# A change to a kernel

A Trainium2 kernel in raw Bass. Each change is traced through the code before it is run; then its result is given, and at the end why.

## The inputs

From the reference program:

~~~python
kernel_name = 'mk_seq_postln_d2_jaxref_r8_37ae21'
~~~

The reference program's inputs, by name, type and shape:

~~~text
L0_attn_x: float32 [4, 1024, 128]
L0_attn_t: float32 [512, 128]
L0_ffn_w_shared_in: float32 [128, 256]
L0_ffn_w_shared_out: float32 [128, 128]
L0_ffn_w1_shared: float32 [128, 256]
L0_ffn_w2: float32 [8, 128, 128]
L0_ffn_w_gate: float32 [128, 8]
L0_ffn_gate_bias: float32 [8]
L1_attn_phazor: float32 [128, 2]
L1_attn_phazor_init: float32 [128, 2]
L1_attn_last_conv_re: float32 [128]
L1_attn_last_conv_im: float32 [128]
L1_ffn_w_shared_in: float32 [128, 256]
L1_ffn_w_shared_out: float32 [128, 128]
L1_ffn_w1_shared: float32 [128, 256]
L1_ffn_w2: float32 [8, 128, 128]
L1_ffn_w_gate: float32 [128, 8]
L1_ffn_gate_bias: float32 [8]
~~~

## The kernel

This version passes the check below. Parts that the changes do not touch are left out, as marked.

~~~python
import numpy as np
import concourse.bass as bass
from concourse import mybir
from contextlib import ExitStack
F32 = mybir.dt.float32
ALU = mybir.AluOpType
ACT = mybir.ActivationFunctionType
AX = mybir.AxisListType
ADD, SUB, MUL = ALU.add, ALU.subtract, ALU.mult
P = 128
BATCH, TIME = 4, 1024
TAPS = 512
CHUNKS = TIME // P
WIDE = BATCH * P
HALF = WIDE // 2
GROUP = 512
TILES = GROUP // P
EXPERTS = 8
HALF_EXPERTS = EXPERTS // 2
EPS = 1e-5
# ... lines 21 to 23 left out
ROOT = float(np.sqrt(3.0) / 2)
ROOT_P = float(1.0 / np.sqrt(P))
GROUPS = 2 * BATCH
UNITS = 2 * GROUPS
ROUTES = 2 * BATCH
NT = 2 * TILES
LAST = UNITS - 1
PARTS = 2
PART_AT = [0, TILES - 1, TILES]
LOGITS = NT * EXPERTS
STRIP = 32
# ... lines 35 to 38 left out
def forward_matrices():
    m = np.zeros((BLOCKS, 4, P, P))
    n2, k2 = np.arange(P)[:, None], np.arange(P)[None, :]
    q_scale = {1: -1, 2: -ROOT, 3: -1, 4: -ROOT, 5: -1}
    for k1 in range(1, 6):
        angle = -2 * np.pi * (k1 + 12 * k2) * n2 / FFT
        c, s, q = np.cos(angle), np.sin(angle), q_scale[k1]
        m[k1] = c, -q * s, s, q * c
    j = np.arange(64)[None, :]
    at0, at6 = -2 * np.pi * 12 * j * n2 / FFT, -2 * np.pi * (6 + 12 * j) * n2 / FFT
    c0, s0, c6, s6 = np.cos(at0), np.sin(at0), np.cos(at6), np.sin(at6)
    s0[:, 0] = np.cos(np.pi * n2[:, 0])
    m[0] = np.hstack([c0, s0]), np.hstack([s0, c0]), np.hstack([c6, s6]), np.hstack([s6, c6])
    return m.astype(np.float32)
def inverse_matrices():
    m = np.zeros((BLOCKS, 4, P, P))
    n2, k2 = np.arange(P)[None, :], np.arange(P)[:, None]
    s_scale = {1: 1, 2: ROOT, 3: -1, 4: ROOT, 5: 1}
    for k1 in range(1, 6):
        angle = 2 * np.pi * (k1 + 12 * k2) * n2 / FFT
        c, s, q = np.cos(angle) * 2 / FFT, np.sin(angle) * 2 / FFT, s_scale[k1]
        m[k1] = c, -s, -s * q, -c * q
    j = np.arange(64)[:, None]
    at0, at6 = 2 * np.pi * 12 * j * n2 / FFT, 2 * np.pi * (6 + 12 * j) * n2 / FFT
    c0, s0, c6, s6 = (f(at) * 2 / FFT for at in (at0, at6) for f in (np.cos, np.sin))
    m[0] = np.vstack([c0, -c0]), np.vstack([-s0, -s0]), np.vstack([c6, -c6]), np.vstack([-s6, -s6])
    m[0, 0, 0] /= 2
    m[0, 0, 64] = np.cos(np.pi * n2[0]) / FFT
    return m.astype(np.float32)
LOADED = 14
FWD_PARTS = [(0, 4), (4, 8), (8, LOADED)]
FWD_SLOT = {3: (0, 1, 1, 14), 1: (2, 3, 3, 15), 5: (4, 5, 5, 16), 2: (6, 17, 7, 18), 4: (8, 19, 9, 20), 0: (10, 11, 12, 13)}
INV_SLOT = {3: (0, 1, 14, 0), 1: (2, 3, 3, 15), 5: (4, 5, 5, 16), 2: (6, 7, 17, 18), 4: (8, 9, 19, 20), 0: (10, 11, 12, 13)}
def loaded(matrices, slots):
    m = np.zeros((P, LOADED, P), np.float32)
# ... lines 74 to 78 left out
def constants():
    return {
        "fwd": loaded(forward_matrices(), FWD_SLOT),
        "inv": loaded(inverse_matrices(), INV_SLOT),
        "ident": np.eye(P, dtype=np.float32),
        "rank": np.tile(np.arange(EXPERTS, 0, -1, dtype=np.float32), (P, 1, 1)),
# ... lines 85 to 97 left out
X_PARTS = [(0, 4), (4, 7), (7, 8)]
# ... lines 99 to 102 left out
SUMMED = [2, 4]
# ... lines 104 to 112 left out
BANKS = [5, 3]
# ... lines 114 to 119 left out
def channel_turns():
    order = [(1, 0), (1, 1), (1, 2), (1, 3)]
    for n in range(UNITS):
        for k in NEXT_TURN.get(n, ()):
            order.append((1, k))
        if 0 <= n - 2 < GROUPS:
            order.append((2, n - 2))
        if 0 <= n - 4 < GROUPS:
# ... lines 128 to 132 left out
def build(nc, d, out):
    ctx = ExitStack()
    with ctx:
        def sb(name, shape, dt=F32):
            return ctx.enter_context(nc.sbuf_tensor(name, shape, dt))
        def sem(name):
            return ctx.enter_context(nc.semaphore(name))
# ... lines 140 to 144 left out
        def home(n, first=0, count=TILES):
            return y_at(n % GROUPS // 2, n % 2 * TILES + first, count)
# ... lines 147 to 151 left out
        def tile_at(half, at, other=None):
            area = (first, second)[half][:, 0:10240].rearrange("p (i c) -> p i c", c=HALF)
            return area[:, at] if other is None else area[:, at:other + 1:other - at]
        flat = [blocks(a[:, 0:10240], 40, HALF) for a in (first, second)]
        u = [[[f[2 * k + i] for i in range(2)] for k in range(BLOCKS)] for f in flat]
        FWD_AT = {name: 12 + i for i, name in enumerate((
# ... lines 158 to 172 left out
        h_shared = blocks(first[:, 9216:10240], 2, GROUP)
        drive = [blocks(second[:, i * 1024:1024 + i * 1024], 2, GROUP) for i in range(2)]
# ... lines 175 to 178 left out
        hs = (blocks(third[:, 0:3072], 6, GROUP) + blocks(third[:, 6144:8704], 5, GROUP) + blocks(hs_more[:], 2, GROUP)
# ... lines 180 to 182 left out
        UNITY = {1.0: ident[:], -1.0: filt[:, 0], 0.5: filt[:, 1], -0.5: filt[:, 2]}
        w_sin = [sb(f"w_sin{l}", [P, 2 * P]) for l in range(2)]
        w_rin = [sb(f"w_rin{l}", [P, 2 * P]) for l in range(2)]
        w_out = [sb(f"w_out{l}", [P, 1 + EXPERTS, P]) for l in range(2)]
# ... lines 187 to 190 left out
        xT = [sb(f"xT{k}", [P, GROUP]) for k in range(GROUPS)]
# ... lines 192 to 196 left out
        ssq, ve, rs = ([sb(f"{n}{i}", [P, TILES]) for i in range(2)] for n in ("ssq", "ve", "rs"))
# ... lines 198 to 202 left out
        eps = sb("eps", [P, NT])
        half_neg, half_pos = sb("half_neg", [P, NT]), sb("half_pos", [P, 1])
# ... lines 205 to 211 left out
        factor = [xT[GROUPS - 2][:], xT[GROUPS - 1][:]]
        def table_tmp(j):
            return xT[4][:, 0:1 << j], xT[5][:, 0:1 << j]
        ps = [ctx.enter_context(nc.psum_tensor(f"ps{i}", [P, GROUP], F32)) for i in range(8)]
# ... lines 216 to 218 left out
        idle_rows = xT[GROUPS - 1][:, 0:HALF]
        last_y = [ps[4], ps[5]]
# ... lines 221 to 228 left out
        gates = nc.dram_tensor("gates", (ROUTES, 2 * EXPERTS * TILES, P), F32).ap()
        x_loaded = [[sem(f"x_loaded{h}_{n}") for n in range(len(X_PARTS))] for h in range(2)]
        t_loaded, param_loaded = sem("t_loaded"), sem("param_loaded")
        fwd_loaded = [sem(f"fwd_loaded{i}") for i in range(3)]
        fwd_made, inv_made = sem("fwd_made"), sem("inv_made")
        inv_loaded, const_loaded = sem("inv_loaded"), sem("const_loaded")
        weights_loaded = [sem(f"weights_loaded{l}") for l in range(2)]
        set_up, padded, rows_set = sem("set_up"), sem("padded"), sem("rows_set")
        tab_sums, factored = sem("tab_sums"), sem("factored")
        dve_t, fwd_step = sem("dve_t"), [sem(f"fwd_step{h}") for h in range(2)]
        unity_made, sums_done, sums_kept = sem("unity_made"), sem("sums_done"), sem("sums_kept")
        t_block, x_block, t_kept = sem("t_block"), sem("x_block"), sem("t_kept")
        products, spectra, z_block, z_kept = sem("products"), sem("spectra"), sem("z_block"), sem("z_kept")
        dve_inv, pool_inv = [sem(f"dve_inv{h}") for h in range(2)], sem("pool_inv")
        inv_scaled = sem("inv_scaled")
        pool_col, pool_tab, act_tab = sem("pool_col"), sem("pool_tab"), sem("act_tab")
        dve_ln1, pool_ln1 = sem("dve_ln1"), sem("pool_ln1")
        normed1 = [sem(f"normed1_{k}") for k in range(GROUPS)]
        mean_found, centred = sem("mean_found"), sem("centred")
        ch_ready, ch_copied = sem("ch_ready"), sem("ch_copied")
        logits_done, logits_kept, logits_turned = sem("logits_done"), sem("logits_kept"), sem("logits_turned")
        dve_gate, exp_done = sem("dve_gate"), sem("exp_done")
        gate_turned, gate_copied = sem("gate_turned"), sem("gate_copied")
        gate_written = [sem(f"gate_written{i}") for i in range(2)]
        spread_done = [[sem(f"spread_done{i}_{part}") for part in range(2)] for i in range(2)]
# ... lines 254 to 259 stand in the diff
        stored = sem("stored")
        out_dram = out.rearrange("b (g n p) c -> p b g n c", p=P, g=2)
        def load_x(engine, half, part):
            lo, hi = X_PARTS[part]
            target = xy[:, half, lo:hi].rearrange("p n c -> p (n c)")
            if part == 2:
                target = tile_at(half, FWD_AT["x3"])
            source = d["L0_attn_x"][:, half, lo:hi].rearrange("p n c -> p (n c)")
            engine.dma_start(target, source).then_inc(x_loaded[half][part], 16)
        def load_fwd(engine, part):
            lo, hi = FWD_PARTS[part]
            engine.dma_start(fwd[:, lo:hi], d["fwd"][:, lo:hi]).then_inc(fwd_loaded[part], 16)
        T_KEPT = 2 * (BLOCKS - 1) + 1
        def spectra_after(half, i):
            return 2 * ((BLOCKS - 1) * half + i + 1)
        def x_turn(n):
            return CH_TURN[(1, n) if n < GROUPS else (3, n - GROUPS)] + 1
        SMALL_STEPS = 2 + 4 * (DOUBLINGS - 1) + 6 * SMALL_TABLES
        TABLES = DOUBLINGS - SMALL_TABLES
        block = ctx.enter_context(nc.Block())
        @block.sync
        def _(sp):
            sp.dma_start(t_in, d["L0_attn_t"]).then_inc(t_loaded, 16)
            load_fwd(sp, 0)
            for part in range(len(X_PARTS)):
# ... lines 285 to 292 left out
            for l in range(2):
# ... lines 294 to 296 left out
                sp.dma_start(w_out[l][:, 0], d[name + "w_shared_out"]).then_inc(weights_loaded[l], 16)
                sp.dma_start(w_out[l][:, 1:], d[name + "w2"].rearrange("e h c -> h e c")).then_inc(weights_loaded[l], 16)
# ... lines 299 to 303 left out
            def write_gates(r):
                sp.wait_ge(gate_copied, r + 1)
                batches = ROUTES_OF[r]
                target = gates[batches[0]:batches[-1] + 1].rearrange("r a c -> (r a) c")
                sp.dma_start(target, gateT[r % 2][0:len(batches) * NT * EXPERTS]).then_inc(gate_written[r % 2], 16)
            def spread_part(n, r, g, part):
                first_row = (2 * g + part) * HALF_EXPERTS * TILES
                rows = gates[r, first_row:first_row + HALF_EXPERTS * TILES].rearrange("a c -> (a c)")
                target = wbc[n % 2][:, part * HALF_EXPERTS:(part + 1) * HALF_EXPERTS]
                sp.dma_start(target.rearrange("p e c -> p (e c)"), rows.partition_broadcast(P)).then_inc(
# ... lines 314 to 324 left out
            def store(n):
                sp.wait_ge(normed, n + 1)
                b, g = (n - GROUPS) // 2, n % 2
                sp.dma_start(out_dram[:, b, g], home(n)).then_inc(stored, 16)
# ... lines 329 to 332 left out
            for n in range(UNITS):
# ... lines 334 to 339 left out
                if n - 1 >= GROUPS:
                    store(n - 1)
            sp.wait_ge(normed, LAST + 1)
            sp.dma_start(out_dram[:, BATCH - 1, 1, 0:PART_AT[1]], home(LAST, 0, PART_AT[1])).then_inc(stored, 16)
            sp.wait_ge(stored, 16 * (GROUPS - 1 + PARTS))
        @block.tensor
        def _(pe):
            mm = nc.tensor.matmul
            def filter_block(i):
# ... lines 349 to 352 left out
                for o in range(2):
                    for q in range(2):
                        if k == 0:
                            last_ = mm(t_ps[i % 2][:, (2 * o + q) * P:(2 * o + q + 1) * P], fwd[:, FWD_SLOT[0][2 * q + o], :],
                                       t_u[:, 0, q, :], start=True, stop=True)
                        else:
                            last_ = mm(t_ps[i % 2][:, o * P:(o + 1) * P], fwd[:, FWD_SLOT[k][2 * o + q], :], t_u[:, k, q, :],
                                       start=(q == 0), stop=(q == 1))
                last_.then_inc(t_block, 1)
# ... lines 362 to 372 left out
            def transform_block(half, kind, i, between=None):
                k, turn = ORDER[i], TURNS[half].index((kind, i))
                bank_free(half, turn)
                if kind == "f":
# ... lines 377 to 380 left out
                    matrices, slots, source, done = fwd, FWD_SLOT[k], u[half][k], x_block
                else:
# ... lines 383 to 386 left out
                    matrices, slots, source, done = inv, INV_SLOT[k], spec[half][k], z_block
                for o in range(2):
                    target = banks[half][turn % BANKS[half]][:, o * HALF:(o + 1) * HALF]
                    if k == 0 and kind == "f":
                        last_ = mm(target, matrices[:, slots[2 * o], :], source[o], start=True, stop=True)
                        continue
                    for q in range(2):
                        rows = prod[i % 2][q][:, o * HALF:(o + 1) * HALF] if k == 0 else source[q]
                        last_ = mm(target, matrices[:, slots[2 * o + q], :], rows, start=(q == 0), stop=(q == 1))
                    if o == 0 and between:
                        between()
                last_.then_inc(done, 1)
            def add_rows(k, between=None):
                for o, terms in enumerate(ROW_SUMS[k]):
                    for n, (name, factor_) in enumerate(terms):
                        rows = xy[:, 1, X_ORDER.index(7)] if name == "x7" else tile_at(1, FWD_AT[name])
                        last_ = mm(ps[SUMMED.index(k)][:, o * HALF:(o + 1) * HALF], UNITY[factor_], rows,
# ... lines 404 to 406 left out
                last_.then_inc(sums_done, 1)
            def channels(norm, k):
# ... lines 409 to 411 left out
                elif norm == 2:
                    pe.wait_ge(normed, k + 1)
                else:
                    pe.wait_ge(normed3, k + 1)
                if turn:
                    pe.wait_ge(ch_copied, turn)
                for t in range(TILES):
                    last_ = nc.tensor.transpose(to_ch[:, t * P:(t + 1) * P], home(k, t, 1).rearrange("p t c -> p (t c)"), ident[:])
                last_.then_inc(ch_ready, 1)
            def tokens3(m):
                pe.wait_ge(subbed, m + 1)
                if m:
                    pe.wait_ge(normed3, m)
                for t in range(TILES):
                    last_ = nc.tensor.transpose(to_tok3[:, t * P:(t + 1) * P], zT[m % 2][:, t * P:(t + 1) * P], ident[:])
                last_.then_inc(z_ready, 1)
            def logits(r):
# ... lines 429 to 434 left out
                for j in range(STRIPS):
                    x = xT[2 * (r % BATCH) + j // 2]
                    last_ = mm(r_strips[STRIP * j:STRIP * (j + 1)], w_gate[l][:],
                               x[:, j % 2 * STRIP_TOKENS:(j % 2 + 1) * STRIP_TOKENS], start=True, stop=True)
                last_.then_inc(logits_done, 1)
            def turn_logits(r):
                pe.wait_ge(logits_kept, r + 1)
                for h in range(2):
                    last_ = nc.tensor.transpose(r_turned[r][:, h * P:(h + 1) * P], logit_rows[:, h * P:(h + 1) * P], ident[:])
                last_.then_inc(logits_turned, 1)
# ... lines 445 to 449 left out
            def shared_gate(n):
                l, x = n // GROUPS, xT[n % GROUPS]
# ... lines 452 to 456 left out
                mm(gate_ps[:], w_sin[l][:, 0:P], x[:], start=True, stop=True).then_inc(gate_done, 1)
            def shared_up(n):
                l, x = n // GROUPS, xT[n % GROUPS]
                if n:
                    pe.wait_ge(h_done, 2 * n - 1)
                else:
                    pe.wait_ge(sums_kept, len(SUMMED))
                mm(shared_ps[:], w_sin[l][:, P:2 * P], x[:], start=True, stop=True).then_inc(up_done, 1)
            def hidden_shared(n):
                shared_gate(n)
                shared_up(n)
            def routed_gate(n):
                l, x = n // GROUPS, xT[n % GROUPS]
                pe.wait_ge(silu_done, 2 * n + 1)
                mm(gate_ps[:], w_rin[l][:, 0:P], x[:], start=True, stop=True).then_inc(gate_done, 1)
            def routed_up(n):
                l, x = n // GROUPS, xT[n % GROUPS]
                if n == 0:
                    pe.wait_ge(dve_gate, 4)
                if n == 1:
                    pe.wait_ge(z_kept, 24)
                if n == 2:
                    pe.wait_ge(scaled, EXPERTS)
                if n >= 3:
                    pe.wait_ge(scaled, EXPERTS * n)
                mm(routed_ps(n)[:], w_rin[l][:, P:2 * P], x[:], start=True, stop=True).then_inc(up_done, 1)
# ... lines 483 to 495 stand in the diff
                l = n // GROUPS
                pe.wait_ge(centred, (l + 1) * (1 + EXPERTS))
                if n == 0:
                    pe.wait_ge(z_kept, 24)
                if n >= 2:
                    pe.wait_ge(normed, n - 1)
                if n == 1:
                    pe.wait_ge(z_kept, 24)
                pe.wait_ge(h_done, 2 * n + 1)
                for t in range(TILES):
                    last_ = tile_rows(y_ps[n % 2], n, t)
                    if t == TILES - 1:
                        last_.then_inc(y_ready, 1)
                    for act_between in between.get(t, ()):
                        act_between()
            def last_experts():
                pe.wait_ge(normed, LAST - 1)
                pe.wait_ge(normed3, GROUPS)
# ... lines 514 to 520 stand in the diff
                if 2 <= n + 1 < UNITS:
                    shared_gate(n + 1)
                    if n - 1 in NEXT_TURN:
                        turn_gates(ROUTE_SLOT[n - 2])
                    shared_up(n + 1)
                if n in NEXT_TURN:
                    batch = ROUTES_OF[ROUTE_SLOT[n - 1]][0]
                    channels(1, NEXT_TURN[n][0])
                    hidden_routed(n + 1)
                    channels(1, NEXT_TURN[n][1])
                    between[0].append(lambda: logits(batch))
                    between[0].append(lambda: channels(2, n - 2))
                    between[0].append(lambda: turn_logits(batch))
                else:
                    if 0 <= n - 2 < GROUPS:
                        channels(2, n - 2)
                    if n - 1 in ROUTE_SLOT:
                        turn_logits(ROUTES_OF[ROUTE_SLOT[n - 1]][0])
                    if 2 <= n + 1 < UNITS:
                        hidden_routed(n + 1)
                if 0 <= n - 3 < GROUPS:
                    between[1].append(lambda: tokens3(n - 3))
                if 0 <= n - 4 < GROUPS:
                    between[1].append(lambda: channels(3, n - 4))
                if n - 1 in ROUTE_SLOT and n not in NEXT_TURN:
# ... lines 546 to 551 left out
                if n == LAST:
# ... lines 553 to 555 left out
            def keep_running(count):
                for _ in range(count):
                    mm(to_ch[:, 0:HALF], idle_rows[:, 0:P], idle_rows, start=True, stop=True)
# ... lines 559 to 613 left out
        def _(act):
            run = nc.scalar.activation
            act.dma_start(params[:], d["params"]).then_inc(param_loaded, 16)
            def keep_filter(i):
                k = ORDER[i]
                act.wait_ge(t_block, i + 1)
                if k == 0:
                    run(t_spec[:, 0:4], t_ps[i % 2][:].rearrange("p (a c) -> p a c", a=4), ACT.Copy).then_inc(t_kept, 1)
                    return
                at = 3 * k + 1
                run(t_spec[:, at:at + 2], t_ps[i % 2][:, 0:2 * P].rearrange("p (a c) -> p a c", a=2), ACT.Copy).then_inc(t_kept, 1)
                run(t_spec[:, at + 2], t_ps[i % 2][:, 0:P], ACT.Copy).then_inc(t_kept, 1)
            def make_forward(part):
                act.wait_ge(fwd_loaded[part], 16)
                if part == 0:
                    run(fwd[:, 14:16], fwd[:, 0:3:2], ACT.Copy, scale=-1.0).then_inc(fwd_made, 1)
                if part == 1:
                    run(fwd[:, 16], fwd[:, 4], ACT.Copy, scale=-1.0).then_inc(fwd_made, 1)
                    run(fwd[:, 17], fwd[:, 7], ACT.Copy, scale=ROOT).then_inc(fwd_made, 1)
                    run(fwd[:, 18], fwd[:, 6], ACT.Copy, scale=-ROOT).then_inc(fwd_made, 1)
                if part == 2:
                    run(fwd[:, 19], fwd[:, 9], ACT.Copy, scale=ROOT).then_inc(fwd_made, 1)
                    run(fwd[:, 20], fwd[:, 8], ACT.Copy, scale=-ROOT).then_inc(fwd_made, 1)
            def make_inverse():
                act.wait_ge(inv_loaded, 16)
                run(inv[:, 14], inv[:, 1], ACT.Copy, scale=-1.0).then_inc(inv_made, 1)
                run(inv[:, 15:17], inv[:, 2:5:2], ACT.Copy, scale=-1.0).then_inc(inv_made, 1)
                run(inv[:, 17:20:2], inv[:, 7:10:2], ACT.Copy, scale=ROOT).then_inc(inv_made, 1)
                run(inv[:, 18:21:2], inv[:, 6:9:2], ACT.Copy, scale=-ROOT).then_inc(inv_made, 1)
            def keep_inverse(half, i):
                bank = banks[half][TURNS[half].index(("i", i)) % BANKS[half]]
                act.wait_ge(z_block, 6 * half + i + 1)
                for o in range(2):
                    run(u[half][ORDER[i]][o], bank[:, o * HALF:(o + 1) * HALF], ACT.Copy).then_inc(z_kept, 1)
            def scale_differences():
                act.wait_ge(dve_inv[1], after(INV, "rm"))
                rows = tile_at(1, INV_AT["rm"], INV_AT["sm"])
                run(rows, rows, ACT.Copy, scale=ROOT).then_inc(inv_scaled, 1)
            def halve_sums():
                act.wait_ge(dve_inv[1], after(INV, "m"))
                run(tile_at(1, INV_AT["ph"], INV_AT["mh"]), tile_at(1, INV_AT["p"], INV_AT["m"]), ACT.Copy, scale=0.5).then_inc(
                    inv_scaled, 1)
            def keep_sums(k):
                n = SUMMED.index(k)
                act.wait_ge(sums_done, n + 1)
                run(tile_at(1, 2 * k, 2 * k + 1), ps[n][:].rearrange("p (i c) -> p i c", i=2), ACT.Copy).then_inc(sums_kept, 1)
            def centre_weights(l):
                act.wait_ge(weights_loaded[l], 16 * (5 + STRIPS))
                for e in range(1 + EXPERTS):
                    run(junk[e], w_out[l][:, e], ACT.Copy, scale=-1.0 / P, accum_out=w_mean[l][:, e:e + 1]).then_inc(mean_found, 1)
                for e in range(1 + EXPERTS):
                    act.wait_ge(mean_found, l * (1 + EXPERTS) + e + 1)
                    run(w_out[l][:, e], w_out[l][:, e], ACT.Identity, bias=w_mean[l][:, e:e + 1]).then_inc(centred, 1)
            def normalise1(k):
                b, g = k // 2, k % 2
                act.wait_ge(pool_ln1, (ln1_piece(k) + 1) * 2)
                for t in range(TILES):
                    chunk = g * TILES + t
                    last_ = run(y_chunk(b, chunk), y_chunk(b, chunk), ACT.Identity,
                                bias=sh1[:, b, chunk:chunk + 1], scale=rs1[:, b, chunk:chunk + 1])
                last_.then_inc(normed1[k], 1)
            def copy_channels(norm, k):
                turn = CH_TURN[(norm, k)]
                act.wait_ge(ch_ready, turn + 1)
                if norm == 2:
                    if k >= 4:
                        act.wait_ge(driven, 2 * (k - 3))
                    target = x2T[k % 4]
                else:
                    if norm == 1 and k == 4:
                        act.wait_ge(tab_sums, 2 * TABLES)
                    if norm == 1 and k == GROUPS - 2:
                        act.wait_ge(factored, 4)
                    target = xT[k][:]
                run(target, to_ch[:], ACT.Copy).then_inc(ch_copied, 1)
# ... lines 689 to 700 left out
                act.wait_ge(dve_gate, gate_steps(r) + 2 * count)
                run(expo[:, 0:count * NT], shifted[:, 0:count * NT], ACT.Exp).then_inc(exp_done, 1)
            def copy_gates(r):
                act.wait_ge(gate_turned, r + 1)
                if r >= 2:
                    act.wait_ge(gate_written[r % 2], 16 * (r // 2))
                rows = len(ROUTES_OF[r]) * NT * EXPERTS
                run(gateT[r % 2][0:rows], r_gateT[0:rows], ACT.Copy).then_inc(gate_copied, 1)
            def tile(n, t):
                return home(n, t, 1).rearrange("p t c -> p (t c)")
            def squares(n):
                act.wait_ge(summed, n + 1)
                if n >= 2:
                    act.wait_ge(pool_ve, n - 1)
                for t in range(TILES):
                    last_ = run(tile(n, t), y_ps[n % 2][:, t * P:(t + 1) * P], ACT.Square, scale=ROOT_P,
                                accum_out=ssq[n % 2][:, t:t + 1])
                last_.then_inc(squared, 1)
            def normalise(n):
                act.wait_ge(pool_rs, n + 1)
                for t in range(TILES):
                    last_ = run(tile(n, t), y_ps[n % 2][:, t * P:(t + 1) * P], ACT.Copy, scale=rs[n % 2][:, t:t + 1])
                last_.then_inc(normed, 1)
            def last_squares(part):
# ... lines 725 to 739 stand in the diff
                    act.wait_ge(pool_rs3, 2 * (m - 1))
                for t in range(TILES):
                    run(tile(m, t), to_tok3[:, t * P:(t + 1) * P], ACT.Copy, scale=-1.0 / P,
                        accum_out=nm3[m % 2][:, t:t + 1]).then_inc(meant3, 1)
                for t in range(TILES):
                    act.wait_ge(meant3, m * TILES + t + 1)
                    last_ = run(tile(m, t), to_tok3[:, t * P:(t + 1) * P], ACT.Square, bias=nm3[m % 2][:, t:t + 1],
                                accum_out=ssq3[m % 2][:, t:t + 1])
                last_.then_inc(squared3, 1)
            def normalise3(m):
                act.wait_ge(pool_rs3, 2 * (m + 1))
                for t in range(TILES):
                    last_ = run(tile(m, t), to_tok3[:, t * P:(t + 1) * P], ACT.Identity,
                                bias=sh3[m % 2][:, t:t + 1], scale=rs3[m % 2][:, t:t + 1])
                last_.then_inc(normed3, 1)
            def table_products(j):
                n, re, im, tmp = 1 << j, powers[:, j, 0:1], powers[:, j, 1:2], table_tmp(j)
                act.wait_ge(pool_tab, SMALL_STEPS)
                if j > SMALL_TABLES:
                    act.wait_ge(tab_sums, 2 * (j - SMALL_TABLES))
                run(cosT[:, n:2 * n], cosT[:, 0:n], ACT.Copy, scale=re).then_inc(act_tab, 1)
                run(tmp[0], sinT[:, 0:n], ACT.Copy, scale=im).then_inc(act_tab, 1)
                run(sinT[:, n:2 * n], sinT[:, 0:n], ACT.Copy, scale=re).then_inc(act_tab, 1)
                run(tmp[1], cosT[:, 0:n], ACT.Copy, scale=im).then_inc(act_tab, 1)
            def factor_products(half):
                at = slice(half * GROUP, (half + 1) * GROUP)
# ... lines 766 to 771 left out
                run(in_re[:, at], cosT[:, at], ACT.Copy, scale=phazor_init[:, 0:1]).then_inc(act_tab, 1)
                run(factor[0], sinT[:, at], ACT.Copy, scale=phazor_init[:, 1:2]).then_inc(act_tab, 1)
                run(in_im[:, at], cosT[:, at], ACT.Copy, scale=phazor_init[:, 1:2]).then_inc(act_tab, 1)
                run(factor[1], sinT[:, at], ACT.Copy, scale=phazor_init[:, 0:1]).then_inc(act_tab, 1)
            def slot(n):
# ... lines 777 to 782 left out
                else:
# ... lines 784 to 789 left out
                    if 0 <= n - 2 < GROUPS:
# ... lines 791 to 797 left out
                if 0 <= n - 4 < GROUPS:
# ... lines 799 to 803 left out
                if 0 <= n - 4 < GROUPS:
# ... lines 805 to 819 left out
                if 0 <= n - 3 < GROUPS:
# ... lines 821 to 832 left out
            for scale in (-1.0, 0.5, -0.5):
                run(UNITY[scale], ident[:], ACT.Copy, scale=scale).then_inc(unity_made, 1)
# ... lines 835 to 844 left out
            copy_channels(1, 1)
            normalise1(3)
            copy_channels(1, 2)
            keep_logits(0)
            copy_channels(1, 3)
            keep_logits(1)
            exponentials(0)
            keep_inverse(1, 0)
            silu(0, 0)
            keep_inverse(1, 1)
            silu(0, 1)
            table_products(3)
            copy_gates(0)
            keep_inverse(1, 2)
            table_products(4)
            keep_inverse(1, 3)
            scale_differences()
            table_products(5)
            keep_inverse(1, 4)
            table_products(6)
            keep_inverse(1, 5)
            silu(1, 0)
            halve_sums()
            silu(1, 1)
            table_products(7)
# ... lines 870 to 880 stand in the diff
            tt, ts_ = nc.gpsimd.tensor_tensor, nc.gpsimd.tensor_scalar
            for l in range(2):
                nc.gpsimd.memset(w_gate[l][:], 0.0).then_inc(padded, 1)
                nc.gpsimd.memset(bias[l][:], 0.0).then_inc(padded, 1)
            nc.gpsimd.memset(half_neg[:], -0.5).then_inc(set_up, 1)
            nc.gpsimd.memset(eps[:], EPS).then_inc(set_up, 1)
            nc.gpsimd.memset(half_pos[:], 0.5).then_inc(set_up, 1)
            nc.gpsimd.memset(euler[:], float(np.e)).then_inc(set_up, 1)
            nc.gpsimd.memset(cosT[:, 0:1], 1.0).then_inc(pool_tab, 1)
            nc.gpsimd.memset(sinT[:, 0:1], 0.0).then_inc(pool_tab, 1)
            zr, zi = powers[:, :, 0], powers[:, :, 1]
            def decay():
                pool.wait_ge(param_loaded, 16)
                pool.wait_ge(set_up, 4)
                tt(col[:, 0:2], phazor, phazor, MUL).then_inc(pool_col, 1)
                pool.wait_ge(pool_col, 1)
                tt(col[:, 2:3], col[:, 0:1], col[:, 1:2], ADD).then_inc(pool_col, 1)
                pool.wait_ge(pool_col, 2)
                tt(col[:, 3:4], col[:, 2:3], half_pos[:, 0:1], ALU.pow).then_inc(pool_col, 1)
                tt(col[:, 4:5], col[:, 2:3], half_neg[:, 0:1], ALU.pow).then_inc(pool_col, 1)
                pool.wait_ge(pool_col, 4)
                ts_(powers[:, 0, 0:2], phazor, col[:, 4:5], None, MUL).then_inc(pool_col, 1)
                ts_(col[:, 5:6], col[:, 3:4], -1.0, None, MUL).then_inc(pool_col, 1)
                pool.wait_ge(pool_col, 6)
                tt(col[:, 6:7], euler[:, 0:1], col[:, 5:6], ALU.pow).then_inc(pool_col, 1)
                pool.wait_ge(pool_col, 7)
            def square_power(j):
# ... lines 908 to 911 left out
                ts_(powers[:, j + 1, 1:2], re, im, 2.0, MUL, MUL).then_inc(pool_tab, 1)
                pool.wait_ge(pool_tab, 2 + 4 * j + 3)
                tt(zr[:, j + 1:j + 2], powers[:, j, 2:3], powers[:, j, 3:4], SUB).then_inc(pool_tab, 1)
            def small_table(j):
# ... lines 916 to 921 left out
                ts_(cosT[:, n:2 * n], cosT[:, 0:n], re, None, MUL).then_inc(pool_tab, 1)
                ts_(tmp[0], sinT[:, 0:n], im, None, MUL).then_inc(pool_tab, 1)
                ts_(sinT[:, n:2 * n], cosT[:, 0:n], im, None, MUL).then_inc(pool_tab, 1)
                ts_(tmp[1], sinT[:, 0:n], re, None, MUL).then_inc(pool_tab, 1)
# ... lines 926 to 933 left out
            def factor_sums(half):
                at = slice(half * GROUP, (half + 1) * GROUP)
# ... lines 936 to 953 left out
            def inverse_sums(part):
# ... lines 955 to 958 left out
                def y(n, other=None):
                    return xy[:, 1, n] if other is None else xy[:, 1, n:other + 1:other - n]
# ... lines 961 to 972 left out
                    own("f")
                    tt(at("s", "w"), at("rm", "sm"), at("uu", "f"), ADD).then_inc(pool_inv, 1)
                    tt(at("qr"), at("q"), at("r"), ADD).then_inc(pool_inv, 1)
                    tt(at("qm", "gv"), at("q", "g"), at("r", "v"), SUB).then_inc(pool_inv, 1)
                    own("qm")
                    tt(y(1, 2), at("qr", "w"), at("s", "gv"), ADD).then_inc(pool_inv, 1)
                if part == 4:
                    tt(y(4, 6), at("w", "ep"), at("gv", "aR"), SUB).then_inc(pool_inv, 1)
                    tt(y(5), at("qr"), at("s"), SUB).then_inc(pool_inv, 1)
                    tt(y(7), at("qm"), at("um"), ADD).then_inc(pool_inv, 1)
            def scale_shift1(piece):
                b, first_, count = LN1_PIECES[piece]
                at = slice(first_, first_ + count)
                pool.wait_ge(dve_ln1, ln1_steps(piece + 1))
                tt(rs1[:, b, at], ve1[:, b, at], half_neg[:, 0:count], ALU.pow).then_inc(pool_ln1, 1)
                pool.wait_ge(pool_ln1, piece * 2 + 1)
                tt(sh1[:, b, at], nm1[:, b, at], rs1[:, b, at], MUL).then_inc(pool_ln1, 1)
            def root(n):
                pool.wait_ge(squared, n + 1)
                tt(ve[n % 2][:], ssq[n % 2][:], eps[:, 0:TILES], ADD).then_inc(pool_ve, 1)
                pool.wait_ge(pool_ve, n + 1)
                if n >= 2:
                    pool.wait_ge(normed, n - 1)
                tt(rs[n % 2][:], ve[n % 2][:], half_neg[:, 0:TILES], ALU.pow).then_inc(pool_rs, 1)
# ... lines 997 to 1007 stand in the diff
                pool.wait_ge(pool_ve3, m + 1)
                if m >= 2:
                    pool.wait_ge(normed3, m - 1)
                tt(rs3[m % 2][:], ve3[m % 2][:], half_neg[:, 0:TILES], ALU.pow).then_inc(pool_rs3, 1)
                pool.wait_ge(pool_rs3, 2 * m + 1)
                tt(sh3[m % 2][:], nm3[m % 2][:], rs3[m % 2][:], MUL).then_inc(pool_rs3, 1)
            def drive_state(m):
                lo, hi = m % 2 * GROUP, (m % 2 + 1) * GROUP
                pool.wait_ge(ch_copied, CH_TURN[(2, m)] + 1)
                if m >= 2:
                    pool.wait_ge(subbed, m - 1)
                else:
                    pool.wait_ge(factored, 2 * (m + 1))
                tt(drive[0][m % 2], x2T[m % 4], in_re[:, lo:hi], MUL).then_inc(driven, 1)
                tt(drive[1][m % 2], x2T[m % 4], in_im[:, lo:hi], MUL).then_inc(driven, 1)
            def turn_state(m):
                lo, hi = m % 2 * GROUP, (m % 2 + 1) * GROUP
                pool.wait_ge(scanned, 2 * m + 2)
                tt(drive[0][m % 2], state[0][:, lo:hi], cosT[:, lo:hi], MUL).then_inc(turned, 1)
                tt(drive[1][m % 2], state[1][:, lo:hi], sinT[:, lo:hi], MUL).then_inc(turned, 1)
                pool.wait_ge(turned, 2 * m + 2)
                if m >= 2:
                    pool.wait_ge(z_ready, m - 1)
                tt(zT[m % 2], drive[0][m % 2], drive[1][m % 2], SUB).then_inc(subbed, 1)
            def slot(n):
# ... lines 1033 to 1045 left out
                if 0 <= n - 2 < GROUPS:
                    drive_state(n - 2)
                if 0 <= n - 3 < GROUPS:
                    root3(n - 3)
                if 0 <= n - 2 < GROUPS:
# ... lines 1051 to 1079 left out
            for part in range(PARTS):
                last_root(part)
        @block.vector
        def _(dve):
            tt, ts_, stt = nc.vector.tensor_tensor, nc.vector.tensor_scalar, nc.vector.scalar_tensor_tensor
            def filter_sums(piece):
# ... lines 1086 to 1089 left out
                if piece == 0:
                    dve.wait_ge(t_loaded, 16)
                    ts_(t0[0:1, :], t0[0:1, :], 1.0, None, ADD).then_inc(dve_t, 1)
# ... lines 1093 to 1174 left out
            def inverse_transform(half, part):
# ... lines 1176 to 1182 left out
                def y(n, other=None):
                    return xy[:, half, n] if other is None else xy[:, half, n:other + 1:other - n]
# ... lines 1185 to 1221 left out
            def moments1(piece):
                b, first_, count = LN1_PIECES[piece]
                at, here = slice(first_, first_ + count), slice(b * NT + first_, b * NT + first_ + count)
# ... lines 1225 to 1238 left out
                ts_(nm1[:, b, at], sums[:, :, 0], -0.5, None, MUL).then_inc(dve_ln1, 1)
                dve.wait_ge(dve_ln1, done + 2)
                stt(qm1[:, b, at], dm1[:, b, at], 0.25, dm1[:, b, at], MUL, MUL).then_inc(dve_ln1, 1)
                ts_(se1[:, b, at], sums[:, :, 1], 1.0 / P, EPS, MUL, ADD).then_inc(dve_ln1, 1)
                dve.wait_ge(dve_ln1, done + 5)
                tt(ve1[:, b, at], se1[:, b, at], qm1[:, b, at], ADD).then_inc(dve_ln1, 1)
            def best(target, source):
                nc.vector.tensor_reduce(target, source, AX.X, ALU.max).then_inc(dve_gate, 1)
            def route_first(r):
# ... lines 1248 to 1262 left out
                for i, b in enumerate(batches):
                    at = slice(i * NT, (i + 1) * NT)
# ... lines 1265 to 1309 left out
                   over_experts(all_(rtotal)).rearrange("p (g t) e -> p g t e", t=TILES), MUL).then_inc(dve_gate, 1)
            def hidden(n, kind):
                dve.wait_ge(up_done, 2 * n + kind + 1)
                dve.wait_ge(silu_done, 2 * n + kind + 1)
                if kind == 0:
                    target, up = h_shared[n % 2], shared_ps[:]
                else:
                    target = up = routed_ps(n)[:]
                tt(target, up, sil[kind], MUL).then_inc(h_done, 1)
            def scale_rows(n, between):
                dve.wait_ge(h_done, 2 * n + 2)
                rows = routed_ps(n)
                if n == 1:
                    dve.wait_ge(spectra, spectra_after(1, BLOCKS - 2))
                    dve.wait_ge(z_kept, 24)
                for e in range(EXPERTS):
                    if e % HALF_EXPERTS == 0:
                        dve.wait_ge(spread_done[n % 2][e // HALF_EXPERTS], 16 * (n // 2 + 1))
                    tt(hs[(EXPERTS * n + e) % 16], rows[:], wbc[n % 2][:, e], MUL).then_inc(scaled, 1)
                    if e in between:
                        between[e]()
            def tiles(ap):
                return ap.rearrange("p (t c) -> p t c", c=P)
            def add_input(n):
                dve.wait_ge(y_ready, n + 1)
# ... lines 1335 to 1343 stand in the diff
            def scan(m):
                lo, hi = m % 2 * GROUP, (m % 2 + 1) * GROUP
                dve.wait_ge(pool_col, 13)
                for part in range(2):
                    dve.wait_ge(driven, 2 * m + part + 1)
                    if m >= 2:
                        dve.wait_ge(turned, 2 * m - 3 + part)
                    if m % 2:
                        dve.wait_ge(scanned, 2 * m - 1 + part)
                    start = state[part][:, lo - 1:lo] if m % 2 else col[:, 10 + part:11 + part]
                    nc.vector.tensor_tensor_scan(state[part][:, lo:hi], col[:, 6:7].to_broadcast([P, GROUP]),
                                                 drive[part][m % 2], start, MUL, ADD).then_inc(scanned, 1)
            def slot(n):
                if n:
                    add_input(n - 1)
                between = {}
                if 2 <= n + 1 < UNITS:
                    hidden(n + 1, 0)
                if n in NEXT_TURN:
                    moments1(ln1_piece(TURN_SLOT[n + 1][0]))
                    hidden(n + 1, 1)
                    route_first(ROUTE_SLOT[n - 1])
                    between[2] = lambda: route_second(ROUTE_SLOT[n - 1])
                else:
                    if n - 1 in ROUTE_SLOT:
# ... lines 1369 to 1375 left out
                if 0 <= n - 3 < GROUPS:
# ... lines 1377 to 1379 left out
                if 0 <= n - 2 < GROUPS:
# ... lines 1381 to 1390 left out
                multiply_spectra(0, i)
            forward_transform(1, 0)
            forward_transform(1, 1)
            for part in range(4):
                inverse_transform(0, part)
            moments1(0)
            inverse_transform(0, 4)
            moments1(1)
            moments1(2)
            multiply_spectra(1, 0)
            multiply_spectra(1, 1)
            multiply_spectra(1, 2)
            multiply_spectra(1, 3)
            forward_transform(1, 2)
            multiply_spectra(1, 4)
            route_first(0)
            route_second(0)
            multiply_spectra(1, 5)
            hidden(0, 0)
            hidden(0, 1)
            inverse_transform(1, 0)
            inverse_transform(1, 1)
            scale_rows(0, {})
            hidden(1, 0)
            hidden(1, 1)
# ... lines 1416 to 1423 stand in the diff
PARAMS = ["L1_attn_phazor", "L1_attn_phazor_init", "L1_attn_last_conv_re", "L1_attn_last_conv_im"]
def laid_out(name, value):
    if name == "L0_attn_x":
        x = value.reshape(2, 2, CHUNKS, P, P).transpose(3, 0, 2, 1, 4)[:, :, X_ORDER]
        return x.reshape(P, 2, CHUNKS, HALF)
    if name == "L0_attn_t":
        return value.reshape(TAPS // P, P, P)[T_ORDER].transpose(1, 0, 2)
    return value
def kernel(**inputs):
    import concourse.bacc as bacc
    from concourse.bass_utils import run_bass_kernel_spmd
    nc = bacc.Bacc("TRN2", target_bir_lowering=False, num_devices=1)
    arrays, aps = {}, {}
    params = np.hstack([inputs[n].reshape(P, -1) for n in PARAMS])
    for name, value in [(n, inputs[n]) for n in INPUTS] + [("params", params)] + list(constants().items()):
        a = np.ascontiguousarray(laid_out(name, value))
        arrays[f"in_{name}"] = a
        aps[name] = nc.dram_tensor(f"in_{name}", a.shape, mybir.dt.from_np(a.dtype), kind="ExternalInput").ap()
    out = nc.dram_tensor("out_0", (BATCH, TIME, P), F32, kind="ExternalOutput").ap()
    build(nc, aps, out)
    r = run_bass_kernel_spmd(nc, [arrays], core_ids=[0])
    return r.results[0]["out_0"]
~~~

## The check

Each version is built for the chip and then run in the instruction-level simulator with its race detector on. The run must end, and the outputs must be finite and agree with the reference within bounds. A version can fail by a data race, a semaphore race, a deadlock, NaN or inf, wrong values, a read of memory that it has not written, or a refusal by the build. The simulator fills memory that was never written with NaN and refuses most reads of bytes that still belong to an earlier tile.

## Change 1, to the kernel above

~~~diff
--- before.py
+++ after.py
@@ -254,6 +254,7 @@
         gate_done, up_done, silu_done, h_done = (sem(n) for n in ("gate_done", "up_done", "silu_done", "h_done"))
         scaled, y_ready, summed = sem("scaled"), sem("y_ready"), sem("summed")
         squared, pool_ve, pool_rs, normed = sem("squared"), sem("pool_ve"), sem("pool_rs"), sem("normed")
+        eps_set, last_normed = sem("eps_set"), sem("last_normed")
         driven, scanned, turned, subbed = sem("driven"), sem("scanned"), sem("turned"), sem("subbed")
         z_ready, z_added = sem("z_ready"), sem("z_added")
         meant3, squared3, pool_ve3, pool_rs3, normed3 = sem("meant3"), sem("squared3"), sem("pool_ve3"), sem("pool_rs3"), sem("normed3")
@@ -483,13 +484,14 @@
             def hidden_routed(n):
                 routed_gate(n)
                 routed_up(n)
-            def tile_rows(target, n, t):
+            def tile_rows(target, n, t, place=None):
                 l, at = n // GROUPS, slice(t * P, (t + 1) * P)
-                mm(target[:, at], h_shared[n % 2][:, at], w_out[l][:, 0], start=True, stop=False)
+                place = at if place is None else place
+                mm(target[:, place], h_shared[n % 2][:, at], w_out[l][:, 0], start=True, stop=False)
                 for e in range(EXPERTS):
                     if t == 0:
                         pe.wait_ge(scaled, EXPERTS * n + e + 1)
-                    last_ = mm(target[:, at], hs[(EXPERTS * n + e) % 16][:, at], w_out[l][:, 1 + e], start=False,
+                    last_ = mm(target[:, place], hs[(EXPERTS * n + e) % 16][:, at], w_out[l][:, 1 + e], start=False,
                                stop=(e == EXPERTS - 1))
                 return last_
             def experts(n, between):
@@ -514,7 +516,7 @@
                 pe.wait_ge(h_done, 2 * LAST + 1)
                 for part in range(PARTS):
                     for t in range(PART_AT[part], PART_AT[part + 1]):
-                        last_ = tile_rows(last_y[part], LAST, t)
+                        last_ = tile_rows(last_y[part], LAST, t, slice((t - PART_AT[part]) * P, (t - PART_AT[part] + 1) * P))
                     last_.then_inc(y_ready, 1)
             def slot(n):
                 between = {t: [] for t in range(TILES)}
@@ -725,15 +727,21 @@
                 act.wait_ge(summed, LAST + part + 1)
                 if part == 0:
                     act.wait_ge(pool_ve, LAST - 1)
+                else:
+                    act.wait_ge(eps_set, 1)
                 for t in range(PART_AT[part], PART_AT[part + 1]):
-                    last_ = run(tile(LAST, t), last_y[part][:, t * P:(t + 1) * P], ACT.Square, scale=ROOT_P,
-                                accum_out=ssq[LAST % 2][:, t:t + 1])
+                    if part == 0:
+                        target, source = tile(LAST, t), last_y[0][:, t * P:(t + 1) * P]
+                    else:
+                        target, source = drive[0][0][:, 0:P + 1], last_y[1][:, 0:P + 1]
+                    last_ = run(target, source, ACT.Square, scale=ROOT_P, accum_out=ssq[LAST % 2][:, t:t + 1])
                 last_.then_inc(squared, 1)
-            def last_normalise(part):
-                act.wait_ge(pool_rs, LAST + part + 1)
-                for t in range(PART_AT[part], PART_AT[part + 1]):
-                    last_ = run(tile(LAST, t), last_y[part][:, t * P:(t + 1) * P], ACT.Copy, scale=rs[LAST % 2][:, t:t + 1])
-                last_.then_inc(normed, 1)
+            def last_normalise(tiles_):
+                act.wait_ge(pool_rs, LAST + 1)
+                for t in tiles_:
+                    last_ = run(tile(LAST, t), last_y[0][:, t * P:(t + 1) * P], ACT.Copy, scale=rs[LAST % 2][:, t:t + 1])
+                if tiles_[-1] == PART_AT[1] - 1:
+                    last_.then_inc(normed, 1)
             def squares3(m):
                 act.wait_ge(z_added, m + 1)
                 if m >= 2:
@@ -870,11 +878,11 @@
             table_products(8)
             for n in range(UNITS):
                 slot(n)
-            for part in range(PARTS):
-                last_squares(part)
-            for part in range(PARTS):
-                last_normalise(part)
-            act.wait_ge(normed, LAST + PARTS)
+            last_squares(0)
+            last_normalise((0, 1))
+            last_squares(1)
+            last_normalise((2,))
+            act.wait_ge(last_normed, 1)
             act.dma_start(out_dram[:, BATCH - 1, 1, PART_AT[1]:TILES], home(LAST, PART_AT[1], TILES - PART_AT[1])).then_inc(stored, 16)
         @block.gpsimd
         def _(pool):
@@ -997,11 +1005,13 @@
             def last_root(part):
                 at = slice(PART_AT[part], PART_AT[part + 1])
                 pool.wait_ge(squared, LAST + part + 1)
-                tt(ve[LAST % 2][:, at], ssq[LAST % 2][:, at], eps[:, at], ADD).then_inc(pool_ve, 1)
-                pool.wait_ge(pool_ve, LAST + part + 1)
+                source = ssq[LAST % 2]
                 if part == 0:
+                    source = ve[LAST % 2]
+                    tt(source[:, at], ssq[LAST % 2][:, at], eps[:, at], ADD).then_inc(pool_ve, 1)
+                    pool.wait_ge(pool_ve, LAST + 1)
                     pool.wait_ge(normed, LAST - 1)
-                tt(rs[LAST % 2][:, at], ve[LAST % 2][:, at], half_neg[:, at], ALU.pow).then_inc(pool_rs, 1)
+                tt(rs[LAST % 2][:, at], source[:, at], half_neg[:, at], ALU.pow).then_inc(pool_rs, 1)
             def root3(m):
                 pool.wait_ge(squared3, m + 1)
                 ts_(ve3[m % 2][:], ssq3[m % 2][:], 1.0 / P, EPS, MUL, ADD).then_inc(pool_ve3, 1)
@@ -1335,9 +1345,14 @@
                 tt(tiles(y_ps[n % 2][:]), tiles(y_ps[n % 2][:]), home(n), ADD).then_inc(summed, 1)
             def last_input(part):
                 lo, hi = PART_AT[part], PART_AT[part + 1]
-                y = tiles(last_y[part][:])[:, lo:hi]
+                y = tiles(last_y[part][:])[:, lo - PART_AT[part]:hi - PART_AT[part]]
                 dve.wait_ge(y_ready, LAST + part + 1)
                 tt(y, y, home(LAST, lo, hi - lo), ADD).then_inc(summed, 1)
+            def last_tile():
+                t = PART_AT[1]
+                dve.wait_ge(pool_rs, LAST + PARTS)
+                ts_(home(LAST, t, 1).rearrange("p t c -> p (t c)"), last_y[1][:, 0:P], rs[LAST % 2][:, t:t + 1], None,
+                    MUL).then_inc(last_normed, 1)
             def add_tokens(m):
                 dve.wait_ge(z_ready, m + 1)
                 tt(tiles(to_tok3[:]), tiles(to_tok3[:]), home(m), ADD).then_inc(z_added, 1)
@@ -1416,8 +1431,11 @@
             scale_rows(1, {})
             for n in range(UNITS):
                 slot(n)
+            dve.wait_ge(normed3, GROUPS)
+            nc.vector.memset(last_y[1][:, P:P + 1], float(np.sqrt(P * EPS))).then_inc(eps_set, 1)
             for part in range(PARTS):
                 last_input(part)
+            last_tile()
 INPUTS = ["L0_attn_x", "L0_attn_t", "L0_ffn_w_shared_in", "L0_ffn_w_shared_out", "L0_ffn_w1_shared", "L0_ffn_w2",
           "L0_ffn_w_gate", "L0_ffn_gate_bias", "L1_ffn_w_shared_in", "L1_ffn_w_shared_out", "L1_ffn_w1_shared", "L1_ffn_w2",
           "L1_ffn_w_gate", "L1_ffn_gate_bias"]
~~~

### Trace

1. Hunks in order.
- Two semaphores are added, `eps_set` and `last_normed`.
- `tile_rows` gets `place`, which sets the PSUM columns and leaves the input columns at `at`.
- `last_experts` passes `slice((t - PART_AT[part]) * P, ...)`. Part 0 keeps columns 0:384 of `last_y[0]` = `ps[4]`; part 1 moves from 384:512 to 0:128 of `last_y[1]` = `ps[5]`.
- `last_squares(1)` waits on `eps_set`, reads 129 columns and writes `drive[0][0][:, 0:129]`.
- `last_normalise` takes tile lists and touches only `last_y[0]`.
- The ScalarE tail is reordered, and its DMA waits on `last_normed`.
- `last_root(1)` drops the eps add and one `pool_ve` increment.
- `last_input` shifts its PSUM view. `last_tile` is new on VectorE.
- A VectorE memset writes column 128 of `ps[5]`.

2. Constants: TILES = 4, `PART_AT` = [0, 3, 4], PARTS = 2, LAST = 15, GROUPS = 8. In part 0, t = 0, 1, 2 gives places 0:128, 128:256, 256:384, as before. In part 1, t = 3 gives place 0:128, with `at` = 384:512 still indexing `h_shared` and `hs`. Ordinary `tile_rows` calls pass no place and fall back to `at`. `last_input(1)` views `[:, 0:1]` and adds `home(LAST, 3, 1)`, which matches the new place.

3. Is the epsilon right? The memset stores sqrt(128e-5), and Square uses scale `ROOT_P` = 1/sqrt(128). The extra term is therefore (sqrt(128e-5)/sqrt(128))^2 = 1e-5 = EPS. The accumulator adds fp32 results along the free dimension, so `ssq[1][:, 3:4]` holds mean square + EPS. `last_root(1)` then raises `source` = `ssq[1]` to -0.5, the same value as before up to rounding.

4. Does the 129-column read see written bytes? Columns 0:128 come from matmuls and the add, ordered by `act.wait_ge(summed, LAST + part + 1)` = 17. Column 128 comes from the memset, ordered by `act.wait_ge(eps_set, 1)`. It is an fp32 write to PSUM by VectorE at a 4-byte address, which is legal. Closed.

5. Does the scratch write to `drive[0][0]` race with GpSimd or VectorE? Its last users are m = 6: `drive_state(6)`, `scan(6)`, `turn_state(6)` and the SUB that increments `subbed` to 7. ScalarE has already run `squares3(7)`, which waits `z_added` 8. That follows `z_ready` 8, which follows `pe.wait_ge(subbed, 8)`. The m = 7 work uses `drive[0][1]`, columns 512:1024 of `second`. The 129 columns fit inside the 512 of the block. Closed by `pe.wait_ge(subbed, m + 1)`.

6. `pool_rs`: units 0 to 14 give 15, `last_root(0)` gives 16 and `last_root(1)` gives 17. ScalarE waits 16 for tiles 0 to 2, and VectorE waits LAST + PARTS = 17 for tile 3. `pool_ve` now ends at 16; its tail waits are 14 in `last_squares(0)` and 16 in `last_root(0)`. No printed wait needs 17.

7. Is `rs[1][:, 3:4]` overwritten too early? Its previous reader is `normalise(13)`. GpSimd waited `normed` >= 14 in `last_root(0)`, before part 1. For `ssq[1]`, the read by `root(13)` is covered by `act.wait_ge(pool_ve, LAST - 1)` = 14, and part 1 follows on the same queue. Closed.

8. Does the ScalarE tail deadlock? `last_normalise((0, 1))` needs `pool_rs` 16, which needs `squared` 16, and that comes from `last_squares(0)` just before it. `last_squares(1)` then gives `squared` 17, `last_root(1)` gives `pool_rs` 17, `last_tile` gives `last_normed` 1, and the DMA issues. VectorE issues both `last_input` calls before waiting for `pool_rs` 17. The `eps_set` producer waits only for `normed3` 8, incremented in ScalarE's slots. No cycle.

9. `normed`: 15 before the tail. `tiles_[-1]` is 1 for the first call, so it does not increment; it is 2 for the second, which makes 16. SyncE waits 16 and stores tiles 0 to 2. Tiles 0 and 1 were written earlier on ScalarE, whose queue the Trainium skill (PSUM page) calls strict FIFO. The removed wait for 17 leaves no other waiter. `stored`: 7 full stores plus two parts is 9 × 16 = 144 = 16 × (7 + 2).

10. `last_tile` reads `ps[5]`, which `last_input(1)` wrote on the same engine. The Trainium skill's VectorE page warns that the drain does not make that read safe. The path here is `summed` 17 → ScalarE → `squared` 17 → GpSimd → `pool_rs` 17 → VectorE, so the add has completed. The same chain covers its overwrite of `home(LAST, 3)` after `last_input(1)` read it, and ScalarE's Square read of `ps[5]`. Operands are PSUM in, an SBUF pointer scalar, SBUF out: legal. ScalarE's part 1 square no longer writes `home(LAST, 3)`, so no second writer is left there.

11. Which tenant does the memset displace in `ps[5]`? The bank names are in left-out lines. `last_experts` waits `normed` 14 and `normed3` 8, the release events of `y_ps[1]` and `to_tok3`. The memset waits only `normed3` 8, which is sufficient if `ps[5]` is `to_tok3`. If it were `y_ps[1]`, `normalise(13)` would be unordered with the memset. Part 0 sitting in the usual bank of an odd unit, with `ps[5]` as `to_tok3`, fits the waits, but no printed line proves it.

12. Can the memset meet the part 1 matmuls in `ps[5]`? The matmuls write columns 0:128 and the memset writes column 128, so no bytes overlap. `first_mm` clears bits and not data, and a VectorE write leaves the bits alone, so either order gives the right value. Yet no semaphore orders TensorE and VectorE here: after `h_done` and `scaled`, TensorE waits on nothing of VectorE. The Trainium skill's PSUM page says that two engines in one bank and quadrant at the same time collide, even at disjoint columns.

13. How near in time are they? VectorE reaches the memset after `add_input(14)`, which starts at `y_ready` 15: one 512-column PSUM add and then one column, under about 1 µs. TensorE, after the same `y_ready` 15, must issue 3 × 9 = 27 part 0 matmuls into `ps[4]` before the first one in `ps[5]`, and it may first wait for `normed` 14. Each fp32 matmul streams 128 columns, at least 53 ns warm, so 27 take over 1.4 µs. Actual overlap is unlikely; only a detector that demands order per bank would object.

14. Weighing. Counts, values, written bytes and the wait graph close. The riskiest new access is `nc.vector.memset(last_y[1][:, P:P + 1], ...)`. Its read is closed by `act.wait_ge(eps_set, 1)` and its bytes are disjoint from every matmul. The remaining doubts are the unordered bank sharing with TensorE and the unseen identity of `ps[5]`; either would show as B. The forecast is a pass.

Verdict before the run: it passes the check (chance of passing: 70 in 100).

### Result

The version failed with a data race.

~~~text
PsumBankConflict: PSUM bank conflict (core 0): PE WRITE(ps5) and the earlier DVE WRITE(ps5) both use PSUM bank 5, partitions 0-31, and nothing orders them: the earlier instruction is DVE instruction #470 and engine PE is only synchronized with DVE instructions through #468.
Prior Instruction I-3603 : DVE Memset wait:S[normed3]>=8 out=[dt.float32@ps5_set+128:[[512, 128], [1, 1]]] mode=Const constant=1024625407  update:S[eps_set]++1
Current Instruction I-1559 :  PE Matmult out=[dt.float32@ps5_set:[[512, 128], [1, 128]]] in=[dt.float32@w_out1_set:[[1152, 128], [1, 128]], dt.float32@first_set+10112:[[10240, 128], [1, 128]]] start_tensor_calc=True stop_tensor_calc=False tile_size=(128, 128) tile_position=(0, 0) 
~~~

## Trying a fix

Step 12 found it: the added memset, DVE #470 on `ps5` column 128, and part 1's first `h_shared` matmul share bank 5, with PE synchronized only through DVE #468. Part 1 needs `eps_set` before its matmuls; part 0 writes `ps[4]` and needs no wait.

~~~diff
--- before.py
+++ after.py
@@ -516,4 +516,6 @@
                 pe.wait_ge(h_done, 2 * LAST + 1)
                 for part in range(PARTS):
+                    if part == 1:
+                        pe.wait_ge(eps_set, 1)
                     for t in range(PART_AT[part], PART_AT[part + 1]):
                         last_ = tile_rows(last_y[part], LAST, t, slice((t - PART_AT[part]) * P, (t - PART_AT[part] + 1) * P))
~~~

The wait puts every part 1 matmul after the memset completes, whose increment is attached to it. The memset needs `normed3` at 8 and VectorE's earlier work, `add_input(14)` included; nothing printed there needs a part 1 matmul, so no cycle appears. `eps_set` rises once, so both waits for 1 hold. Later `ps5` accesses follow `y_ready` 17, `summed` 17 and `pool_rs` 17. A hidden fault in left-out lines remains the small risk. Chance of passing: 90 in 100.

The patched version passed the check.

The run confirms that `pe.wait_ge(eps_set, 1)` under `if part == 1:` orders the memset before every part 1 matmul; the patched version was not run on a chip. It cures the fault and keeps the whole change. What it gives up is the freedom to start part 1 before the memset. ScalarE's own `eps_set` wait is implied through `summed` 17, with or without the patch, and is harmless.

## Why change 1 failed

The rule that decides the case is the PSUM rule that step 12 cites: order is needed by bank and quadrant, and disjoint columns do not help. Before the change, VectorE's only tail access to `ps[5]` was `last_input(1)`, after `y_ready` 17 and so after the part 1 matmuls. The added memset waits for `normed3` 8, as `last_experts` does; two waits on the same count do not order the memset and the part 1 matmuls against each other.

On a chip, a real overlap would raise `PSUM_COLLISION` and could drop the memset's write. Whether the two overlap in time there is not run.

The trace in hindsight. Step 12 found the exact pair and the missing order, and cited the bank rule. Step 13 then set it aside: "Actual overlap is unlikely; only a detector that demands order per bank would object." The check runs with a race detector on and fails a version for a data race, so a timing estimate could not close the step.

Step 14 says that the "wait graph" closes, which is false: no wait orders the memset and the part 1 matmuls. It also counts "bytes are disjoint from every matmul" in the memset's favour, although step 12 had said that disjoint columns still collide. It does keep the unordered bank sharing as a doubt, but forecasts a pass over it.

Step 11's doubt over an earlier tenant of `ps[5]` is untouched by the repair, and the patched version passed, so the check found no fault there. The counts in steps 2, 6 and 9 hold on recount.

To carry over. When a change adds a read or a write of a PSUM bank that another engine also reads or writes, find a semaphore path that orders the two accesses wherever they share a bank and a 32-partition quadrant; disjoint columns and a timing estimate do not replace it.
